# Patch embedding, multi-head attention and a routed mixture-of-experts layer with normalization

A Trainium2 kernel in raw Bass, and a series of changes to it. Each change is traced through the code, then its result is given.

The kernel first runs eight groups of eight images: the PE embeds patches, forms scores, transposes probabilities and projects heads; the scalar engine empties PSUM banks and takes exponentials; the vector engine masks, reduces and normalizes; the Pool engine applies the softmax terms and computes the inverse square roots. The sync engine loads inputs and weights and stores the normalized rows. The kernel then routes tokens to experts, scatters rows into `xbuf`, sends tiles of 128 rows through up, SiLU and down stages into `ybuf`, and adds and normalizes the results. Each engine has its own program, and the order between them comes from semaphores whose counts grow with the group or tile number. Attention buffers such as `S`, `PT`, `oT` and `stats` are carved out of the weight tensor `W` by `arena`.

## The inputs

The reference program's inputs, by name, type and shape:

~~~text
x: float32 [64, 3, 96, 96]
L0_tok_W: float32 [192, 768]
L0_tok_b: float32 [192]
L0_attn_w_qkv: float32 [192, 576]
L0_attn_w_proj: float32 [192, 192]
L0_attn_b_proj: float32 [192]
L0_attn_temperature: float32 [12, 1, 1]
L0_ffn_input_ids: int32 [1, 512]
L0_ffn_gate_w: float32 [192, 8]
L0_ffn_gate_bias: float32 [8]
L0_ffn_w1: float32 [8, 192, 768]
L0_ffn_w2: float32 [8, 768, 192]
L0_ffn_w3: float32 [8, 192, 768]
L0_ffn_w1s: float32 [192, 768]
L0_ffn_w2s: float32 [768, 192]
L0_ffn_w3s: float32 [192, 768]
~~~

## The kernel

This version passes the check below. Parts that the changes do not touch are left out, as marked.

~~~python
from contextlib import ExitStack
import numpy as np
import concourse.bass as bass
from concourse import mybir
ALU = mybir.AluOpType
ACT = mybir.ActivationFunctionType
AX = mybir.AxisListType
F32 = mybir.dt.float32
I32 = mybir.dt.int32
IMAGES, CHAN, SIDE, PATCH = 64, 3, 96, 16
GRID = SIDE // PATCH
N = GRID * GRID
TOKENS = IMAGES * N
D_IN = CHAN * PATCH * PATCH
C = 192
KI = D_IN // 128
HC = C // 2
HEADS, HD = 12, 16
HH = 3
TRIPLES = HEADS // HH
RT = 64 + HH * HD
ROWS = HH * N
G = 8
GT = G * N
GROUPS = IMAGES // G
TM = 96
TILES = TOKENS // TM
GTILES = GT // TM
E, I = 8, 768
IC = I // 128
UPF = 2 * 2 * I
WF = UPF + IC * C
XT = 128
SHT = TOKENS // XT
RTILES = (2 * TOKENS + E * (XT - 1)) // XT
ALLT = SHT + RTILES
XROWS = ALLT * XT
SCALE = HD ** -0.5
EPS = 1e-5
LIMIT = 10.0
SILU_LIMIT = LIMIT / (1.0 + float(np.exp(-LIMIT)))
BIG = 1e30
ROUTE_SOFTPLUS, ROUTE_CHOICES = 11, 24
def _columns(fields):
    at, out = 0, {}
    for name, width in fields:
        out[name] = (at, at + width)
        at += width
    return out, at
PAR, PAR_W = _columns([
    ("wtok", KI * C), ("wq", 2 * 2 * RT), ("wk", 2 * 2 * RT), ("wv", 2 * C), ("wproj", 2 * C),
    ("btok", 2), ("bproj", 2), ("wgate", 2 * E), ("temp", TRIPLES), ("gbias", E)])
CON, CON_W = _columns([
    ("ident", 128), ("before", TM), ("eye", N), ("qmask", HH), ("omask", HH), ("rank8", E),
    ("steps", SHT), ("tileno", RTILES)])
def build_program(nc, xT, params, consts, w_up, w_down, out, xbuf, ybuf):
    ctx = ExitStack()
    def sb(name, shape, dt=F32):
        return ctx.enter_context(nc.sbuf_tensor(name, shape, dt))
    def sem(name):
        return ctx.enter_context(nc.semaphore(name))
    with ctx:
        W = sb("W", [128, (E + 1) * WF])
# ... lines 64 to 75 left out
        def arena(parts, *shape):
            n = int(np.prod(shape))
            v = W[0:parts, arena_at[0]:arena_at[0] + n]
            arena_at[0] += n
            assert arena_at[0] <= E * WF
            if len(shape) == 1:
                return v
            names = [f"d{i}" for i in range(len(shape))]
            return v.rearrange(f"p ({' '.join(names)}) -> p {' '.join(names)}",
                               **{n_: s for n_, s in zip(names, shape)})
# ... lines 86 to 91 left out
        S = [arena(ROWS, 16, 64) for _ in range(2)]
        PT = [arena(128, 2, TRIPLES * ROWS) for _ in range(2)]
        oT = arena(RT, 2, GT)
        tmask = arena(ROWS, 2, 2, N)
        h1T = arena(HC, GTILES, 2, TM)
        smax = arena(ROWS, 2, 16)
        ssum = arena(ROWS, 2, 16)
        h1g = arena(TM, GTILES, C)
        stats = arena(TM, GTILES, 6)
        mv = arena(TM, GTILES, 2)
        veps = arena(TM, GTILES)
        rstd = arena(TM, GTILES)
        ntemp = arena(ROWS, TRIPLES)
        xt = sb("xt", [128, 2, C])
# ... lines 106 to 111 left out
        def routing(i, *shape):
            v = par[0:TM, i * TILES * E:i * TILES * E + int(np.prod(shape))]
            return v.rearrange("p (k e) -> p k e", k=shape[0]) if len(shape) == 2 else v
        assert 14 * TILES * E <= PAR["wgate"][0]
        FS, FB = 4, 6
        FQ = TILES // FB
# ... lines 118 to 122 left out
        bank = [ctx.enter_context(nc.psum_tensor(f"bank{i}", [128, 512], F32)) for i in range(8)]
        def P(name):
            a, b = PAR[name]
            return par[:, a:b]
        def K(name):
            a, b = CON[name]
            return con[:, a:b]
# ... lines 130 to 156 left out
        s_T = sem("probsT_done")
        s_PT = sem("probsT_ready")
        s_O = sem("heads_done")
        s_oT = sem("heads_ready")
        s_pj = sem("proj_done")
        s_var = sem("var_ready")
        s_rstd = sem("rstd_ready")
        s_h1 = sem("h1_ready")
        s_h1o = sem("h1_out")
        s_h1k = sem("h1_kept")
        s_hTd = sem("h1T_done")
        s_h1T = sem("h1T_ready")
        s_lg = sem("logits_done")
        s_lgr = sem("logits_ready")
        s_ntemp = sem("temperature_mask")
        s_st = sem("stats_ready")
        s_ag = sem("mean_var_ready")
        s_su = sem("sums_ready")
        s_ext = sem("heads_partly_read")
        s_route = sem("routing_chain")
        s_ract = sem("routing_act")
        s_sq = sem("sqrt_ready")
        s_cnt = sem("counts_done")
        s_pos = sem("positions_ready")
        s_scat = sem("rows_dispatched")
        s_xl = [sem(f"x_in{i}") for i in range(2)]
        s_xd = sem("xT_done")
        s_xT = sem("xT_ready")
        s_ud = sem("up_done")
        s_sg = sem("silu_ready")
        s_ur2 = sem("up_clipped")
        s_h = sem("h_ready")
        s_hd = sem("hT_tile_done")
        s_hTt = sem("hT_tile_ready")
        s_yd = sem("y_done")
        s_y = sem("y_ready")
        s_yo = [sem(f"y_out{i}") for i in range(2)]
        s_f = [sem(f"chosen_rows_in{i}") for i in range(FS)]
        s_fs = [sem(f"shared_rows_in{i}") for i in range(FS)]
        s_fa = sem("rows_added")
        s_fst = sem("final_stats")
        s_fag = sem("final_mean_var")
        s_fv = sem("final_var")
        s_fr = sem("final_rstd")
        s_fn = sem("final_rows")
        s_fo = sem("output_stored")
        def wait_apart(eng, signal, count):
            count = count if isinstance(count, int) else eng.compute_val(count)
            eng.wait_ge(s_par, 32)
            eng.wait_ge(signal, count)
        block = ctx.enter_context(nc.Block())
        halves = [(h, h * 4) for h in range(2)]
        @block.sync
        def _(sp):
            def load_group(g):
                sp.dma_start(xin, xT[:, :, bass.ds(g * GT, GT)].rearrange("c p n -> p c n")).then_inc(s_xin, 16)
            def store_out(q):
                sp.wait_ge(s_fn, q + 1)
                sp.dma_start(out[q * FB * TM:(q + 1) * FB * TM, :].rearrange("(t p) n -> p t n", p=TM),
                             h1[:, q * FB:(q + 1) * FB, :]).then_inc(s_fo, 16)
            def load_expert(e):
                sp.dma_start(W[0:HC, e * WF:e * WF + UPF], w_up[e]).then_inc(s_w[e], 16)
                sp.dma_start(W[:, e * WF + UPF:(e + 1) * WF], w_down[e]).then_inc(s_w[e], 16)
            def store_h1(g):
                sp.wait_ge(s_h1, g * GTILES + GTILES)
                sp.dma_start(xbuf[bass.ds(g * GT, GT), :].rearrange("(t p) n -> p t n", p=TM),
                             h1g).then_inc(s_h1o, 16)
                sp.dma_start(h1[:, bass.ds(g * GTILES, GTILES), :], h1g).then_inc(s_h1k, 16)
            sp.dma_start(par[:, :], params).then_inc(s_par, 16)
            sp.dma_start(con[:, :], consts).then_inc(s_par, 16)
            load_group(0)
            sp.wait_ge(s_tok, 2)
            load_group(1)
            sp.wait_ge(s_zero, 1)
            sp.dma_start(xbuf[TOKENS:XROWS, :].rearrange("(t p) n -> p t n", p=128),
                         zero[:, :].rearrange("p (o n) -> p o n", o=1).to_broadcast([128, RTILES, C])
                         ).then_inc(s_zfill, 16)
            load_expert(E)
            for e in range(E - 3):
                load_expert(e)
            with sp.Fori(0, GROUPS - 2) as g:
                sp.wait_ge(s_tok, g * 2 + 4)
                load_group(g + 2)
                store_h1(g)
            store_h1(GROUPS - 2)
            store_h1(GROUPS - 1)
            sp.wait_ge(s_lgr, GROUPS)
            sp.wait_ge(s_pj, GROUPS * GTILES)
            sp.wait_ge(s_h1, GROUPS * GTILES)
            sp.wait_ge(s_h1o, 16 * GROUPS)
            sp.wait_ge(s_h1k, 16 * GROUPS)
            for e in range(E - 3, E):
                load_expert(e)
            def load_x(i, b):
                sp.dma_start(xt[:, b, :], xbuf[bass.ds(i * XT, XT), :]).then_inc(s_xl[b], 16)
            def store_y(i, b):
                sp.wait_ge(s_y, i + 1)
                sp.dma_start(ybuf[bass.ds(i * XT, XT), :], yy[:, b, :]).then_inc(s_yo[b], 16)
            def step(i, b, routed=False):
                sp.wait_ge(s_xd, i + 1)
                load_x(i + 2, b)
                store_y(i - 1, 1 - b)
            sp.wait_ge(s_h1o, 16 * GROUPS)
            load_x(0, 0)
            load_x(1, 1)
            sp.wait_ge(s_xd, 1)
            load_x(2, 0)
            with sp.Fori(0, 7) as it:
                step(it * 2 + 1, 1)
                step(it * 2 + 2, 0)
            step(15, 1)
            sp.wait_ge(s_scat, 16 * 2 * TILES)
            step(16, 0)
            with sp.Fori(0, (ALLT - 2 - 17) // 2) as it:
                step(it * 2 + 17, 1)
                step(it * 2 + 18, 0)
# ... lines 273 to 278 left out
                    if k >= FS:
                        sp.wait_ge(s_fa, 3 * (k - FS) + 3)
                    sp.dma_start(fin[:, k % FS, 0, :], ybuf[k * TM:(k + 1) * TM, :]).then_inc(s_fs[k % FS], 16)
                if q > 0:
                    store_out(q - 1)
            store_out(FQ - 1)
            sp.wait_ge(s_fo, 16 * FQ)
        @block.tensor
        def _(pe):
            def embed(g):
                pe.wait_ge(s_xin, g * 16 + 16)
                if not (isinstance(g, int) and g == 0):
                    pe.wait_ge(s_v, g * 2)
                for mt in range(2):
                    for c in range(KI):
                        m = pe.matmul(bank[mt][0:HC, 0:GT], wtok[:, c, mt * HC:(mt + 1) * HC], xin[:, c, :],
                                      start=(c == 0), stop=(c == KI - 1))
                    m.then_inc(s_tok, 1)
            def qk(g):
                pe.wait_ge(s_hT, g * 2 + 2)
                for x, (w, b0) in enumerate(((wq, 0), (wk, 6))):
                    for tp in range(2):
                        for c in range(2):
                            m = pe.matmul(bank[b0 + tp][0:RT, 0:GT], w[0:HC, c, tp, :], hT[:, c, :, 0:N],
                                          start=(c == 0), stop=(c == 1))
                        m.then_inc(s_qk, 1)
            def values(g):
                pe.wait_ge(s_q, g * 2 + 2)
                for half in range(2):
                    for pair in range(2):
                        at = half * 4 + pair * 2
                        for c in range(2):
                            st = hT[:, c, at:at + 2, :].rearrange("p r m -> p (r m)")
                            m = pe.matmul(bank[half][:, pair * C:(pair + 1) * C], st, wv[0:HC, c, :],
                                          start=(c == 0), stop=(c == 1))
                    m.then_inc(s_vd, 1)
            def scores(g, h):
                if h == 0:
                    pe.wait_ge(s_q, g * 2 + 2)
                    pe.wait_ge(s_k, g * 2 + 2)
                else:
                    pe.wait_ge(s_h1, g * GTILES)
                for tp in range(2):
                    for b in range(4):
                        for j in range(2):
                            im, at = h * 4 + b, (tp * 4 + b) * N
                            m = pe.matmul(bank[4 + 2 * h + j][0:ROWS, at:at + N],
                                          qblk[64 * j:64 * j + 48, tp, im, :],
                                          kT[64 * j:64 * j + 48, tp, im * N:(im + 1) * N], start=True, stop=True)
                m.then_inc(s_S, 1)
            def probsT(g, h):
                pe.wait_ge(s_pn, g * 2 + h + 1)
                for pair in range(2):
                    for j in range(2):
                        for tp in range(2):
                            at = ((j * 2 + tp) * 2 + pair) * 2
                            src = S[h][:, at:at + 2, :].rearrange("p r m -> p (r m)")
                            m = pe.transpose(bank[2 + pair][:, (tp * 2 + j) * ROWS:(tp * 2 + j + 1) * ROWS],
                                             src, ident[0:ROWS, 0:ROWS])
                    m.then_inc(s_T, 1)
            def heads(g, h):
                pe.wait_ge(s_v, g * 2 + 2)
                if h == 1:
                    pe.wait_ge(s_oT, g * 4 + 2)
                else:
                    pe.wait_ge(s_sm, g * 2 + 1)
                wait_apart(pe, s_PT, g * 4 + 2 * h + 2)
                for r in range(2):
                    for tp in range(2):
                        for pair in range(2):
                            for j in range(2):
                                t = 2 * tp + j
                                at = (tp * 2 + pair) * ROWS
                                wide = 64 if j == 0 else 48
                                m = pe.matmul(bank[4 + r][64 * j:64 * j + wide, at:at + ROWS],
                                              vv[64 * r:64 * r + N, h * 2 + pair, t * 48:t * 48 + wide],
                                              PT[h][64 * r:64 * r + N, pair, t * ROWS:(t + 1) * ROWS],
                                              start=True, stop=True)
                    m.then_inc(s_O, 1)
            def proj(g):
                pe.wait_ge(s_oT, g * 4 + 4)
                pe.wait_ge(s_h0b, g + 1)
                for t in range(GTILES):
                    o = bank[6 + t // 2][0:TM, (t % 2) * C:(t % 2 + 1) * C]
                    for tp in range(2):
                        pe.matmul(o, oT[:, tp, t * TM:(t + 1) * TM], wproj[0:RT, tp, :],
                                  start=(tp == 0), stop=False, skip_group_check=True)
                    for c in range(2):
                        m = pe.matmul(o[:, c * HC:(c + 1) * HC], h0b[:, c, t * TM:(t + 1) * TM],
                                      ident[0:HC, 0:HC], start=False, stop=(c == 1), skip_group_check=True)
                    m.then_inc(s_pj, 1)
            def router_T(g):
                pe.wait_ge(s_h1, g * GTILES + GTILES)
                for t in range(GTILES):
                    for c in range(2):
                        at = ((t % 2) * 2 + c) * TM
                        m = pe.transpose(bank[2 + t // 2][0:HC, at:at + TM],
                                         h1g[:, t, c * HC:(c + 1) * HC], ident[0:TM, 0:TM])
                    if t > 0:
                        m.then_inc(s_hTd, 1)
            def router(g):
                pe.wait_ge(s_h1T, g * 2 + 2)
                for t in range(GTILES):
                    for c in range(2):
                        m = pe.matmul(bank[3][0:TM, 400 + t * E:400 + (t + 1) * E], h1T[:, t, c, :], wgate[0:HC, c, :],
                                      start=(c == 0), stop=(c == 1))
                m.then_inc(s_lg, 1)
# ... lines 386 to 389 left out
            values(0)
            def group(g, first=False, last=False):
                scores(g, 0)
                scores(g, 1)
                if not first:
                    router_T(g - 1)
                if not last:
                    embed(g + 1)
                if not first:
                    router(g - 1)
                    pe.wait_ge(s_lgr, g)
                probsT(g, 0)
                heads(g, 0)
                if not last:
                    pe.wait_ge(s_sm, g * 2 + 2)
                    qk(g + 1)
                probsT(g, 1)
                heads(g, 1)
                if not last:
                    values(g + 1)
                    pe.wait_ge(s_k, g * 2 + 4)
                proj(g)
            group(0, first=True)
            with pe.Fori(1, GROUPS - 1) as g:
                group(g)
            group(GROUPS - 1, last=True)
            router_T(GROUPS - 1)
            router(GROUPS - 1)
            def counts():
                pe.wait_ge(s_route, ROUTE_CHOICES)
                rows = routing(13, TILES * E)
                pe.matmul(bank[0][0:TM, 0:TILES * E], K("before")[0:TM], rows, start=True, stop=True)
                pe.matmul(bank[1][0:TM, 0:TILES * E], ones[:, :], rows, start=True, stop=True).then_inc(s_cnt, 1)
            def X(i, b):
                pe.wait_ge(s_xl[b], (i - b) * 8 + 16)
                for c in range(2):
                    m = pe.transpose(bank[7][0:HC, c * XT:(c + 1) * XT], xt[:, b, c * HC:(c + 1) * HC], ident)
                m.then_inc(s_xd, 1)
            def U(i, b, off):
                pe.wait_ge(s_xT, i + 1)
                for k in range(2):
                    if not (isinstance(i, int) and i == 0):
                        pe.wait_ge(s_sg if k == 0 else s_ur2, i)
                    for n in range(2):
                        for c in range(2):
                            m = pe.matmul(bank[2 * k + n][:, 0:I // 2], xtT[:, b, c, :],
                                          W[0:HC, bass.ds(off + (k * 2 + c) * I + n * (I // 2), I // 2)],
                                          start=(c == 0), stop=(c == 1))
                    m.then_inc(s_ud, 1)
            def H(i):
                pe.wait_ge(s_h, i + 1)
                for q in range(2):
                    for c in range(3):
                        ic = q * 3 + c
                        m = pe.transpose(bank[4 + q][:, c * XT:(c + 1) * XT], hh[:, ic * 128:(ic + 1) * 128], ident)
                    m.then_inc(s_hd, 1)
            def D(i, off):
                pe.wait_ge(s_hTt, i * 2 + 2)
                if not (isinstance(i, int) and i == 0):
                    pe.wait_ge(s_y, i)
                for ic in range(IC):
                    m = pe.matmul(bank[6][:, 0:C], hhT[:, ic, :], W[:, bass.ds(off + UPF + ic * C, C)],
                                  start=(ic == 0), stop=(ic == IC - 1))
                m.then_inc(s_yd, 1)
            def expert_of(i):
                return pe.value_load(tile_w[0:1, bass.ds(i - SHT, 1)], min_val=0, max_val=(E - 1) * WF)
            def step(i, b, prev, cur, last=False):
                H(i - 1)
                U(i, b, cur)
                D(i - 1, prev)
                if not last:
                    X(i + 1, 1 - b)
            shared = E * WF
            pe.wait_ge(s_w[E], 32)
            pe.wait_ge(s_h1, GROUPS * GTILES)
            counts()
            X(0, 0)
            pe.wait_ge(s_pos, 1)
            U(0, 0, shared)
            X(1, 1)
            with pe.Fori(0, 8) as it:
                step(it * 2 + 1, 1, shared, shared)
                step(it * 2 + 2, 0, shared, shared)
# ... lines 473 to 476 left out
            step(18, 0, shared, expert_of(18))
            with pe.Fori(0, (ALLT - 19 - 2) // 2) as it:
                step(it * 2 + 19, 1, expert_of(it * 2 + 18), expert_of(it * 2 + 19))
                step(it * 2 + 20, 0, expert_of(it * 2 + 19), expert_of(it * 2 + 20))
# ... lines 481 to 485 left out
        def _(act):
            def hT_out(g):
                if not (isinstance(g, int) and g == 0):
                    act.wait_ge(s_h0b, g)
                for mt in range(2):
                    act.wait_ge(s_tok, g * 2 + mt + 1)
                    nc.scalar.activation(hT[:, mt, :, 0:N], bank[mt][0:HC, 0:GT].rearrange("p (b n) -> p b n", b=G), ACT.Identity,
                                         bias=P("btok")[0:HC, mt:mt + 1]).then_inc(s_hT, 1)
            def k_out(g):
                for tp in range(2):
                    act.wait_ge(s_qk, g * 4 + 3 + tp)
                    nc.scalar.copy(kT[:, tp, :], bank[6 + tp][0:RT, 0:GT]).then_inc(s_k, 1)
            def v_out(g):
                for half in range(2):
                    act.wait_ge(s_vd, g * 2 + half + 1)
                    nc.scalar.copy(vv[:, half * 2:half * 2 + 2, :],
                                   bank[half][:, 0:2 * C].rearrange("p (a n) -> p a n", a=2)).then_inc(s_v, 1)
            def exps(g, h):
                act.wait_ge(s_sub, g * 2 + h + 1)
                nc.scalar.activation(S[h][:, :, 0:N], S[h][:, :, 0:N], ACT.Exp).then_inc(s_ex, 1)
            def probsT_out(g, h):
                for pair in range(2):
                    act.wait_ge(s_T, g * 4 + h * 2 + pair + 1)
                    nc.scalar.copy(PT[h][:, pair, :], bank[2 + pair][:, 0:TRIPLES * ROWS]).then_inc(s_PT, 1)
            def h1T_out(g):
                act.wait_ge(s_hTd, g * 2 + 1)
                nc.scalar.copy(h1T[:, 0:2, :, :], bank[2][0:HC, 0:4 * TM]
                               .rearrange("p (t c n) -> p t c n", t=2, c=2)).then_inc(s_h1T, 1)
                act.wait_ge(s_hTd, g * 2 + 2)
                nc.scalar.copy(h1T[:, 2, :, :], bank[3][0:HC, 0:2 * TM]
                               .rearrange("p (c n) -> p c n", c=2)).then_inc(s_h1T, 1)
            def logits_out(g):
                act.wait_ge(s_lg, g + 1)
                nc.scalar.copy(logits[:, bass.ds(g * GTILES, GTILES), :], bank[3][0:TM, 400:400 + GTILES * E]
                               .rearrange("p (t e) -> p t e", t=GTILES)).then_inc(s_lgr, 1)
            def group(g, first=False, last=False):
                exps(g, 0)
                if not first:
                    h1T_out(g - 1)
                if not last:
                    hT_out(g + 1)
                if not first:
                    logits_out(g - 1)
                exps(g, 1)
                probsT_out(g, 0)
                if not last:
                    k_out(g + 1)
                probsT_out(g, 1)
                if not last:
                    v_out(g + 1)
            act.wait_ge(s_par, 32)
# ... lines 537 to 539 left out
            v_out(0)
            group(0, first=True)
            with act.Fori(1, GROUPS - 1) as g:
                group(g)
            group(GROUPS - 1, last=True)
            h1T_out(GROUPS - 1)
            logits_out(GROUPS - 1)
            act.wait_ge(s_route, 1)
            nc.scalar.activation(routing(1, TILES * E), routing(0, TILES * E), ACT.Exp, scale=-1.0).then_inc(s_ract, 1)
            act.wait_ge(s_route, 2)
            nc.scalar.activation(routing(3, TILES * E), routing(2, TILES * E), ACT.Ln).then_inc(s_ract, 1)
            def x_out(i, b):
                act.wait_ge(s_xd, i + 1)
                nc.scalar.copy(xtT[:, b, :, :], bank[7][0:HC, 0:2 * XT].rearrange("p (c n) -> p c n", c=2)).then_inc(s_xT, 1)
            def silu(i):
                act.wait_ge(s_ud, i * 2 + 1)
                if not (isinstance(i, int) and i == 0):
                    act.wait_ge(s_h, i)
                for n in range(2):
                    a = nc.scalar.activation(sg[:, n * (I // 2):(n + 1) * (I // 2)], bank[n][:, 0:I // 2], ACT.Silu)
                a.then_inc(s_sg, 1)
            def hT_tile_out(i):
                for q in range(2):
                    act.wait_ge(s_hd, i * 2 + q + 1)
                    nc.scalar.copy(hhT[:, q * 3:q * 3 + 3, :], bank[4 + q][:, 0:3 * XT]
                                   .rearrange("p (c n) -> p c n", c=3)).then_inc(s_hTt, 1)
            def step(i, b, last=False):
                hT_tile_out(i - 1)
                silu(i)
                if not last:
                    x_out(i + 1, 1 - b)
            x_out(0, 0)
            silu(0)
            x_out(1, 1)
            with act.Fori(0, (ALLT - 3) // 2) as it:
                step(it * 2 + 1, 1)
                step(it * 2 + 2, 0)
# ... lines 577 to 580 left out
        def _(dve):
            V = nc.vector
            def q_out(g):
                for tp in range(2):
                    dve.wait_ge(s_qk, g * 4 + 1 + tp)
                    src = bank[tp][0:RT, 0:GT].rearrange("p (b o n) -> p b o n", b=G, o=1).to_broadcast([RT, G, HH, N])
                    msk = K("qmask")[0:RT].rearrange("p (o h u) -> p o h u", o=1, u=1).to_broadcast([RT, G, HH, N])
                    V.tensor_tensor(qblk[:, tp].rearrange("p b (h n) -> p b h n", h=HH), src, msk,
                                    ALU.mult).then_inc(s_q, 1)
            def mask_max(g, h):
                dve.wait_ge(s_S, g * 2 + h + 1)
                for j in range(2):
                    m = V.tensor_tensor(S[h][:, j * 8:j * 8 + 8, 0:N].rearrange("p (t b) m -> p t b m", t=2),
                                        bank[4 + 2 * h + j][0:ROWS, 0:8 * N].rearrange("p (t b m) -> p t b m", t=2, b=4),
                                        tmask[:, j].rearrange("p t (o m) -> p t o m", o=1)
                                        .to_broadcast([ROWS, 2, 4, N]), ALU.mult)
                m.then_inc(s_sm, 1)
                dve.wait_ge(s_sm, g * 2 + h + 1)
                V.tensor_reduce(smax[:, h, :], S[h][:, :, 0:N],
                                AX.X, ALU.max, negate=True).then_inc(s_mx, 1)
            def sums(g, h):
                dve.wait_ge(s_ex, g * 2 + h + 1)
                V.tensor_reduce(ssum[:, h, :], S[h][:, :, 0:N],
                                AX.X, ALU.add).then_inc(s_su, 1)
                dve.wait_ge(s_su, g * 2 + h + 1)
                V.reciprocal(ssum[:, h, :], ssum[:, h, :]).then_inc(s_sr, 1)
            def heads_out(g, h):
                for r in range(2):
                    dve.wait_ge(s_O, g * 4 + h * 2 + r + 1)
                for k in range(HH):
                    for r in range(2):
                        src = bank[4 + r][0:RT, 0:4 * ROWS].rearrange("p (t a x) -> p t a x", t=2, a=2)[:, :, :, k * N:(k + 1) * N]
                        at = (h * 4 + r * 2) * N
                        dst = oT[:, :, at:at + 2 * N].rearrange("p t (a n) -> p t a n", a=2)
                        msk = K("omask")[0:RT, k:k + 1]
                        if k == 0:
                            V.tensor_scalar(dst, src, msk, None, ALU.mult).then_inc(s_ext, 1)
                        else:
                            dve.wait_ge(s_ext, g * 8 + h * 4 + (k - 1) * 2 + r + 1)
                            V.scalar_tensor_tensor(out=dst, in0=src, scalar=msk, in1=dst, op0=ALU.mult,
                                                   op1=ALU.add).then_inc(s_ext if k < HH - 1 else s_oT, 1)
            def norm(g):
                for t in range(GTILES):
                    dve.wait_ge(s_pj, g * GTILES + min(2 * (t // 2) + 2, GTILES))
                    V.bn_stats(stats[:, t, :], bank[6 + t // 2][0:TM, (t % 2) * C:(t % 2 + 1) * C]).then_inc(s_st, 1)
                for t in range(GTILES):
                    wait_apart(dve, s_st, g * GTILES + t + 1)
                    V.bn_aggr(mv[:, t, :], stats[:, t, :]).then_inc(s_ag, 1)
                dve.wait_ge(s_ag, g * GTILES + GTILES)
                V.tensor_scalar(veps, mv[:, :, 1], EPS, None, ALU.add).then_inc(s_var, 1)
                dve.wait_ge(s_rstd, g + 1)
                if not (isinstance(g, int) and g == 0):
                    dve.wait_ge(s_h1o, g * 16)
                    dve.wait_ge(s_h1k, g * 16)
                    dve.wait_ge(s_hTd, g * 2)
                for t in range(GTILES):
                    V.tensor_scalar(h1g[:, t, :], bank[6 + t // 2][0:TM, (t % 2) * C:(t % 2 + 1) * C],
                                    mv[:, t, 0:1], rstd[:, t:t + 1], ALU.subtract, ALU.mult).then_inc(s_h1, 1)
            def group(g, last=False):
                mask_max(g, 0)
                mask_max(g, 1)
                sums(g, 0)
                sums(g, 1)
                heads_out(g, 0)
                if not last:
                    q_out(g + 1)
                heads_out(g, 1)
                norm(g)
            dve.wait_ge(s_par, 32)
            V.tensor_scalar(ntemp, P("temp")[0:ROWS], -1.0, None, ALU.mult).then_inc(s_ntemp, 1)
            dve.wait_ge(s_ntemp, 1)
            for tp in range(2):
                for j in range(2):
                    t = 2 * tp + j
                    V.tensor_scalar(tmask[:, j, tp, :], K("eye")[0:ROWS], ntemp[:, t:t + 1], 1.0,
                                    ALU.mult, ALU.add).then_inc(s_ntemp, 1)
            dve.wait_ge(s_ntemp, 5)
            dve.wait_ge(s_zero, 1)
            q_out(0)
            with dve.Fori(0, GROUPS - 1) as g:
                group(g)
            group(GROUPS - 1, last=True)
            n = [0]
            def link(ins):
                n[0] += 1
                ins.then_inc(s_route, 1)
                dve.wait_ge(s_route, n[0])
            TE = TILES * E
            flat, bias = (lambda i: routing(i, TE)), P("gbias")[0:TM]
            cube = lambda i: routing(i, TILES, E)
            over_k = lambda v: v.rearrange("p (o e) -> p o e", o=1).to_broadcast([TM, TILES, E])
            over_e = lambda v: v.rearrange("p (k o) -> p k o", o=1).to_broadcast([TM, TILES, E])
            L = logits[:, :, :].rearrange("p k e -> p (k e)")
            dve.wait_ge(s_lgr, GROUPS)
            dve.wait_ge(s_pj, GROUPS * GTILES)
            dve.wait_ge(s_lg, GROUPS)
            link(V.scalar_tensor_tensor(out=flat(0), in0=L, scalar=-1.0, in1=L, op0=ALU.mult, op1=ALU.max))
            dve.wait_ge(s_ract, 1)
            link(V.tensor_scalar(flat(2), flat(1), 1.0, None, ALU.add))
            link(V.tensor_scalar(flat(4), flat(2), -1.0, None, ALU.add))
            link(V.tensor_scalar(flat(5), flat(4), 0.0, None, ALU.is_equal))
            link(V.tensor_tensor(flat(4), flat(4), flat(5), ALU.add))
            link(V.reciprocal(flat(4), flat(4)))
            link(V.tensor_tensor(flat(4), flat(4), flat(1), ALU.mult))
            link(V.tensor_tensor(flat(5), flat(5), flat(1), ALU.mult))
            dve.wait_ge(s_ract, 2)
            link(V.tensor_tensor(flat(4), flat(4), flat(3), ALU.mult))
            link(V.tensor_tensor(flat(4), flat(4), flat(5), ALU.add))
            link(V.scalar_tensor_tensor(out=flat(6), in0=L, scalar=0.0, in1=flat(4), op0=ALU.max, op1=ALU.add))
            assert n[0] == ROUTE_SOFTPLUS
            dve.wait_ge(s_sq, 1)
            link(V.tensor_tensor(cube(8), cube(7), over_k(bias), ALU.add))
            for c, chosen in ((0, 9), (1, 10)):
                top, rank = flat(11)[:, 0:TILES], flat(11)[:, TILES:2 * TILES]
                link(V.tensor_reduce(top, cube(8), AX.X, ALU.max))
                link(V.tensor_tensor(cube(12), cube(8), over_e(top), ALU.is_equal))
                link(V.tensor_tensor(cube(12), cube(12), over_k(K("rank8")[0:TM]), ALU.mult))
                link(V.tensor_reduce(rank, cube(12), AX.X, ALU.max))
                link(V.tensor_tensor(cube(chosen), cube(12), over_e(rank), ALU.is_equal))
                if c == 0:
# ... lines 701 to 715 left out
            while d < TILES:
                V.tensor_copy(cube(b)[:, 0:d, :], cube(a)[:, 0:d, :])
                link(V.tensor_tensor(cube(b)[:, d:, :], cube(a)[:, d:, :], cube(a)[:, 0:TILES - d, :], ALU.add))
                a, b, d = b, (2 if b == 1 else 1), d * 2
            incl = a
            count = cube(incl)[:, TILES - 1, :]
            link(V.tensor_tensor(flat(3), flat(incl), flat(0), ALU.subtract))
            link(V.tensor_tensor(flat(3), flat(3), bank[0][0:TM, 0:TE], ALU.add))
            ge = routing(4, E, SHT)
            link(V.tensor_tensor(ge, count.rearrange("p (e o) -> p e o", o=1).to_broadcast([TM, E, SHT]),
                                 K("steps")[0:TM].rearrange("p (o s) -> p o s", o=1).to_broadcast([TM, E, SHT]), ALU.is_gt))
            ends, ends2 = flat(11)[:, 0:E], flat(11)[:, E:2 * E]
# ... lines 728 to 746 left out
            link(V.tensor_reduce(tw, own, AX.X, ALU.add))
            link(V.tensor_scalar(tw, tw, float(E - 1), float(WF), ALU.min, ALU.mult))
            V.tensor_copy(tile_w[:, :], tw).then_inc(s_pos, 1)
            def up_h(i):
                dve.wait_ge(s_ud, i * 2 + 2)
                for k in range(2):
                    m = V.tensor_scalar(up[:, k * (I // 2):(k + 1) * (I // 2)], bank[2 + k][:, 0:I // 2], LIMIT, -LIMIT,
                                        ALU.min, ALU.max)
                m.then_inc(s_ur2, 1)
                dve.wait_ge(s_ur2, i + 1)
                dve.wait_ge(s_sg, i + 1)
                if not (isinstance(i, int) and i == 0):
                    dve.wait_ge(s_hd, i * 2)
                V.scalar_tensor_tensor(out=hh[:, :], in0=sg[:, :], scalar=SILU_LIMIT, in1=up[:, :], op0=ALU.min,
                                       op1=ALU.mult).then_inc(s_h, 1)
            def y_out(i, b, reused=True):
                dve.wait_ge(s_yd, i + 1)
                if reused:
                    dve.wait_ge(s_yo[b], (i - b) * 8)
                V.tensor_copy(yy[:, b, :], bank[6][:, 0:C]).then_inc(s_y, 1)
# ... lines 767 to 770 left out
            y_out(1, 1, reused=False)
            with dve.Fori(0, (ALLT - 3) // 2) as it:
                up_h(it * 2 + 3)
                y_out(it * 2 + 2, 0)
# ... lines 775 to 777 left out
            def final_norm(q):
                dve.wait_ge(s_fr, q + 1)
                for k in range(q * FB, (q + 1) * FB):
                    m = V.tensor_scalar(h1[:, k, :], h1[:, k, :], fmv[:, k, 0:1], frs[:, k:k + 1], ALU.subtract, ALU.mult)
                m.then_inc(s_fn, 1)
            for q in range(FQ):
                for k in range(q * FB, (q + 1) * FB):
# ... lines 785 to 787 left out
                    if k == 0:
                        dve.wait_ge(s_h1k, 16 * GROUPS)
                    V.tensor_tensor(acc, acc, fin[:, f, 0, :], ALU.add).then_inc(s_fa, 1)
                    for c in range(2):
# ... lines 792 to 805 left out
        def _(pool):
            PO = nc.gpsimd
# ... lines 808 to 813 left out
            def h0b_out(g):
                if not (isinstance(g, int) and g == 0):
                    pool.wait_ge(s_pj, g * GTILES)
                wait_apart(pool, s_hT, g * 2 + 2)
                for mt in range(2):
                    for half in range(2):
                        m = PO.tensor_scalar(
                            h0b[:, mt, half * 4 * N:(half + 1) * 4 * N].rearrange("p (r a n) -> p r a n", r=2, a=2),
                            hT[:, mt, half * 4:half * 4 + 4, 0:N].rearrange("p (a r) n -> p r a n", a=2),
                            P("bproj")[0:HC, mt:mt + 1], None, ALU.add)
                m.then_inc(s_h0b, 1)
            def per_segment(h, v, wait, op, done, g):
                pool.wait_ge(wait, g * 2 + h + 1)
                s = S[h][:, :, 0:N]
                PO.tensor_tensor(s, s, v[:, h, :].rearrange("p (s o) -> p s o", o=1).to_broadcast([ROWS, 16, N]),
                                 op).then_inc(done, 1)
            def group(g, last=False):
                for h in range(2):
                    per_segment(h, smax, s_mx, ALU.add, s_sub, g)
                for h in range(2):
                    per_segment(h, ssum, s_sr, ALU.mult, s_pn, g)
                pool.wait_ge(s_var, g + 1)
                PO.tensor_tensor(rstd, veps, mhalf[:, 0:GTILES], ALU.pow).then_inc(s_rstd, 1)
                if not last:
                    h0b_out(g + 1)
            h0b_out(0)
            with pool.Fori(0, GROUPS - 1) as g:
                group(g)
            group(GROUPS - 1, last=True)
            pool.wait_ge(s_route, ROUTE_SOFTPLUS)
            PO.tensor_tensor(routing(7, TILES * E), routing(6, TILES * E), phalf[:, :], ALU.pow).then_inc(s_sq, 1)
            pool.wait_ge(s_pos, 1)
            pool.wait_ge(s_zfill, 16)
            pool.wait_ge(s_h1k, 16 * GROUPS)
            for k in range(TILES):
                for c in range(2):
                    PO.indirect_dma_start(xbuf[:, :], bass.IndirectOffsetOnAxis(ap=pos[:, c, k:k + 1], axis=0),
                                          h1[:, k, :], None).then_inc(s_scat, 16)
            def final_rstd(q):
                pool.wait_ge(s_fv, q + 1)
                PO.tensor_tensor(frs[:, q * FB:(q + 1) * FB], fve[:, q * FB:(q + 1) * FB], mhalf[:, 0:FB],
                                 ALU.pow).then_inc(s_fr, 1)
# ... lines 856 to 868 left out
def _pack(columns, width, rows, fields):
    out = np.zeros((rows, width), np.float32)
    for name, v in fields.items():
        a, b = columns[name]
        out[:v.shape[0], a:b] = v.reshape(v.shape[0], b - a)
    return out
def _triples(w):
    w = w.reshape(*w.shape[:-1], 2, 2, HH * HD)
    out = np.zeros((*w.shape[:-3], 2, RT), np.float32)
    out[..., 0:48] = w[..., 0, :]
    out[..., 64:112] = w[..., 1, :]
    return out
def _chunks(w, p):
    return np.moveaxis(w.reshape(-1, p, *w.shape[1:]), 0, 1)
def kernel(x, L0_tok_W, L0_tok_b, L0_attn_w_qkv, L0_attn_w_proj, L0_attn_b_proj, L0_attn_temperature,
           L0_ffn_input_ids, L0_ffn_gate_w, L0_ffn_gate_bias, L0_ffn_w1, L0_ffn_w2, L0_ffn_w3, L0_ffn_w1s,
           L0_ffn_w2s, L0_ffn_w3s):
    import concourse.bacc as bacc
    from concourse.bass_utils import run_bass_kernel_spmd
    f = lambda a: np.asarray(a)
# ... lines 889 to 907 left out
    consts = _pack(CON, CON_W, 128, {
        "ident": np.eye(128, dtype=np.float32),
        "before": np.triu(np.ones((TM, TM), np.float32), 1),
        "eye": np.tile(np.eye(N, dtype=np.float32), (HH, 1)),
# ... lines 912 to 926 left out
    aps = {n: nc.dram_tensor(n, a.shape, F32, kind="ExternalInput").ap() for n, a in arrays.items()}
    out = nc.dram_tensor("out", (TOKENS, C), F32, kind="ExternalOutput").ap()
    xbuf = nc.dram_tensor("xbuf", (XROWS, C), F32, kind="Internal").ap()
    ybuf = nc.dram_tensor("ybuf", (XROWS, C), F32, kind="Internal").ap()
# ... lines 931 to 934 left out
~~~

## The check

Each version is built for the chip and then run in the instruction-level simulator with its race detector on. The run must end, and the outputs must be finite and agree with the reference within bounds. A version can fail by a data race (a PSUM bank conflict among them), a semaphore race, a deadlock, NaN or inf, wrong values, a read of memory that it has not written, or a refusal by the build. The simulator fills memory that was never written with NaN and refuses most reads of bytes that still belong to an earlier tile.

## Change 1, to the kernel above

~~~diff
--- before.py
+++ after.py
@@ -316,7 +316,7 @@
                 if h == 0:
                     pe.wait_ge(s_q, g * 2 + 2)
                     pe.wait_ge(s_k, g * 2 + 2)
-                else:
+                elif not (isinstance(g, int) and g == 0):
                     pe.wait_ge(s_h1, g * GTILES)
                 for tp in range(2):
                     for b in range(4):
@@ -342,7 +342,6 @@
                     pe.wait_ge(s_oT, g * 4 + 2)
                 else:
                     pe.wait_ge(s_sm, g * 2 + 1)
-                wait_apart(pe, s_PT, g * 4 + 2 * h + 2)
                 for r in range(2):
                     for tp in range(2):
                         for pair in range(2):
@@ -657,7 +656,8 @@
             dve.wait_ge(s_ntemp, 5)
             dve.wait_ge(s_zero, 1)
             q_out(0)
-            with dve.Fori(0, GROUPS - 1) as g:
+            group(0)
+            with dve.Fori(1, GROUPS - 1) as g:
                 group(g)
             group(GROUPS - 1, last=True)
             n = [0]
~~~

The change skips the PE's `s_h1` wait in `scores(0, 1)`, removes the `s_PT` wait from `heads`, and runs the vector engine's `group(0)` ahead of a loop that now starts at 1. Two things are to be checked: whether `PT[h]` is fully written by `probsT_out` before `heads` reads it, and whether `bank[6]` and `bank[7]` are free when `scores(0, 1)` writes them.

`heads(g, h)` feeds `PT[h][64 * r:64 * r + N, pair, t * ROWS:(t + 1) * ROWS]`, a part of `W`, to the PE. The scalar engine fills `PT[h]` in `probsT_out`: one copy of 432 columns per pair, each behind `s_T` and each adding 1 to `s_PT`. In group 0 the PE issues `probsT(0, 0)` and then `heads(0, 0)`, which waits only for `s_v` at 2 and `s_sm` at 1. Both were reached before `s_pn` let the transposes start. The copy of pair 1 needs `s_T` at 2, raised by the last transpose, and the third matmul after that transpose already reads pair 1. The PE therefore reads `W` columns still to be written.

The missing order also lets `probsT(0, 1)` overwrite `bank[2]` and `bank[3]` under those copies. That comes later in PE order, so the read is met first.

At `bank[6]` and `bank[7]`, `scores(0, 0)` has already waited for `s_k` at 2, both reads of `k_out(0)`. The skipped wait asked for `s_h1` at 0.

Verdict: it reads memory that it has not written, or goes out of bounds.

Result: the version read memory that it had not written, or went out of bounds.

~~~text
RuntimeError: Attempt to read data for sbuf tensor W (id: 6) accessed memory that's uninitialized
~~~

## Change 2, to the kernel above

~~~diff
--- before.py
+++ after.py
@@ -621,7 +621,7 @@
                                                    op1=ALU.add).then_inc(s_ext if k < HH - 1 else s_oT, 1)
             def norm(g):
                 for t in range(GTILES):
-                    dve.wait_ge(s_pj, g * GTILES + min(2 * (t // 2) + 2, GTILES))
+                    dve.wait_ge(s_pj, g * GTILES + t + 1)
                     V.bn_stats(stats[:, t, :], bank[6 + t // 2][0:TM, (t % 2) * C:(t % 2 + 1) * C]).then_inc(s_st, 1)
                 for t in range(GTILES):
                     wait_apart(dve, s_st, g * GTILES + t + 1)
~~~

The change makes each `bn_stats` in `norm` wait on `s_pj` for its own tile `t`, where it waited for all the tiles that share its bank. Two things are to be checked: whether no matmul of `proj` writes `bank[6]` while `bn_stats` reads it, and whether the count `g * GTILES + t + 1` is reached only after all matmuls of tile `t` are complete.

`proj` writes tile `t` to `bank[6 + t // 2]` at columns `(t % 2) * C:(t % 2 + 1) * C`. With `C = 192`, tiles 0 and 1 share `bank[6]`, columns 0 to 383, on partitions 0 to 95; tile 2 lies in `bank[7]`. For `g = 0`, `bn_stats` of tile 0 now waits for `s_pj` at 1. At that count the PE goes straight on to the four matmuls of tile 1, since `proj` waits only ahead of its loop. The vector engine then reads columns 0 to 191 while the PE writes columns 192 to 383. The Trainium skill's page "PSUM — Partial Sum Buffer" states that two engines must not use one bank and 32-partition quadrant at once, even at disjoint columns. Three quadrants are shared here.

The increment of `s_pj` sits on the last of a tile's four matmuls, and matmuls complete in program order. The count `g * GTILES + t + 1` therefore does cover tile `t`'s data. It does not cover the neighbour's writes, and on the chip the collision can corrupt the read.

Verdict: it fails with a data race.

Result: the version failed with a data race.

~~~text
PsumBankConflict: PSUM bank conflict (core 0): DVE READ(bank6) and the earlier PE WRITE(bank6) both use PSUM bank 6, partitions 0-31, and nothing orders them: the earlier instruction is PE instruction #144 and engine DVE is only synchronized with PE instructions through #140. Two engines may not access one 2048-byte PSUM bank within the same 32-partition quadrant at the same time, reads included and whether or not their bytes overlap (here partitions 0-95 on PE and 0-95 on DVE): the bank is one single-ported RAM per partition and the hardware does not arbitrate. On trn2 the NEFF runs to completion and NRT reports TRAINIUM_NC_ERROR_TYPE_PSUM_COLLISION (NRT_EXEC_COMPLETED_WITH_ERR, code 1004), a colliding read can return corrupted data and a colliding Activation or DVE write is mostly dropped; measured for every pairing of a PE write, an Activation read or write and a DVE read or write in one block, clean across quadrants and across banks. Order the two with a semaphore wait, or put them on different banks. (neuron-cc's scheduler fences such pairs, in a pass concourse does not run; Tile serializes the accesses to each PSUM bank.)
[cut]
~~~

## Change 3, to the kernel above

~~~diff
--- before.py
+++ after.py
@@ -201,7 +201,7 @@
         s_fn = sem("final_rows")
         s_fo = sem("output_stored")
         def wait_apart(eng, signal, count):
-            count = count if isinstance(count, int) else eng.compute_val(count)
+            count = count if isinstance(count, int) else eng.snap(count)
             eng.wait_ge(s_par, 32)
             eng.wait_ge(signal, count)
         block = ctx.enter_context(nc.Block())
@@ -316,7 +316,7 @@
                 if h == 0:
                     pe.wait_ge(s_q, g * 2 + 2)
                     pe.wait_ge(s_k, g * 2 + 2)
-                else:
+                elif not (isinstance(g, int) and g == 0):
                     pe.wait_ge(s_h1, g * GTILES)
                 for tp in range(2):
                     for b in range(4):
@@ -657,7 +657,8 @@
             dve.wait_ge(s_ntemp, 5)
             dve.wait_ge(s_zero, 1)
             q_out(0)
-            with dve.Fori(0, GROUPS - 1) as g:
+            group(0)
+            with dve.Fori(1, GROUPS - 1) as g:
                 group(g)
             group(GROUPS - 1, last=True)
             n = [0]
~~~

The change makes `wait_apart` take a non-integer count through `eng.snap`, skips the `s_h1` wait in `scores(0, 1)`, and peels `group(0)` from the vector engine's loop. Two things are to be checked: whether each wait in `wait_apart` compares its signal with the current iteration's count, and whether the peeled `group(0)` and the loop from 1 keep every semaphore count of `norm` in step.

`wait_apart` runs `eng.snap(count)`, then `eng.wait_ge(s_par, 32)`, then `eng.wait_ge(signal, count)`. In a loop the count is an expression in `g`, such as `g * 4 + 2 * h + 2`. The snap stands in the loop body, so each trip reads the loop register afresh. The wait between has the constant 32, met by the two 16-count loads of `par` and `con`, and the register advances only between trips. Each signal is compared with the current trip's count.

The vector engine now runs group 0, trips 1 to 6 and group 7: eight groups, as `GROUPS` is 8. Each `norm` adds 3 to `s_st`, 3 to `s_ag`, 1 to `s_var` and 3 to `s_h1`. `norm(0)` waits for `s_st` at 1, 2, 3, and trip 1 starts at 4. With the integer 0 its guard leaves out waits whose counts are multiples of 0. `scores(0, 1)` likewise drops a wait for `s_h1` at 0, and `scores(0, 0)` has already waited for `s_k` at 2.

Verdict: it passes the check.

Result: the version passed the check.

## Change 4, to the kernel above

~~~diff
--- before.py
+++ after.py
@@ -201,7 +201,7 @@
         s_fn = sem("final_rows")
         s_fo = sem("output_stored")
         def wait_apart(eng, signal, count):
-            count = count if isinstance(count, int) else eng.compute_val(count)
+            count = count if isinstance(count, int) else eng.snap(count)
             eng.wait_ge(s_par, 32)
             eng.wait_ge(signal, count)
         block = ctx.enter_context(nc.Block())
~~~

The change makes `wait_apart` turn a non-integer count into a value with `eng.snap(count)` in place of `eng.compute_val(count)`. Two things are to be checked: whether the value still holds the current iteration's count when `eng.wait_ge(signal, count)` runs after the `s_par` wait, and whether `norm`, which calls `wait_apart` once per tile inside the loop, gets a correct count for each `s_st` wait.

Inside a loop the count is an expression: `g * 4 + 2 * h + 2` on the PE, `g * GTILES + t + 1` on the vector engine, and `g * 2 + 2` with `g + 1` for `g` on the Pool engine. `eng.snap(count)` is placed in the loop body on the engine that waits, so it captures the value of the running trip. The next instruction, `eng.wait_ge(s_par, 32)`, uses a constant and is met once `par` and `con` have each added 16. The loop register does not advance until the trip ends, so the final wait still uses this trip's count.

`norm` calls `wait_apart` for `t` of 0, 1 and 2. The name `count` is local, so the three calls produce three values: `3g + 1`, `3g + 2` and `3g + 3`. All three `bn_stats` are queued ahead of the first `bn_aggr`, each adds 1 to `s_st`, and the vector queue is strict FIFO. Trip 6 ends at 21, and group 7 passes the integers 22, 23, 24. Each `bn_aggr` therefore follows its own `stats`.

Verdict: it passes the check.

Result: the version passed the check.
